# A change to a kernel

A Trainium2 kernel in raw Bass for eight cores. Each change is traced through the code before it is run; then its result is given, and at the end why.

## The inputs

From the reference program:

~~~python
kernel_name = 'mk_recurrent_d1_jaxref_2048_f9881f'
def setup_inputs(seed: int = 0):
    np.random.seed(seed)
    _w = jnp.asarray
    def _L0_attn_setup():
        import jax, jax.numpy as jnp
        import numpy as np
        H = 16
        KVH = 4
        D = 128
        HID = 2048
        EPS = 1e-06
        GROUPS = H // KVH
        def elu_plus_one(x):
            return jax.nn.elu(x) + 1.0
        def _repeat_kv(x, b, s):
            x = x.reshape(b, s, KVH, 1, D)
            x = jnp.broadcast_to(x, (b, s, KVH, GROUPS, D))
            return x.reshape(b, s, H * D)
        def _split_heads(x, b, s, nh):
            return x.reshape(b, s, nh, D).transpose(0, 2, 1, 3)
        key = jax.random.key(seed)
        ks = jax.random.split(key, 8)
        s = 0.02
        return {'hidden_states': jax.random.normal(ks[0], (2, 4096, HID), jnp.float32), 'Wq': jax.random.normal(ks[1], (H * D, HID), jnp.float32) * s, 'bq': jnp.zeros((H * D,), jnp.float32), 'Wk': jax.random.normal(ks[2], (KVH * D, HID), jnp.float32) * s, 'bk': jnp.zeros((KVH * D,), jnp.float32), 'Wv': jax.random.normal(ks[3], (KVH * D, HID), jnp.float32) * s, 'bv': jnp.zeros((KVH * D,), jnp.float32), 'Wo': jax.random.normal(ks[4], (HID, H * D), jnp.float32) * s}
    _L0_attn_in = _L0_attn_setup()
    def _L0_ffn_setup():
        import jax, jax.numpy as jnp
        import numpy as np
        @jax.custom_vjp
        def ste_sign(x):
            return jnp.sign(x)
        def _ste_fwd(x):
            return (jnp.sign(x), None)
        def _ste_bwd(_, g):
            return (g,)
        ste_sign.defvjp(_ste_fwd, _ste_bwd)
        D_MODEL = 2048
        D_HIDDEN = 8192
        key = jax.random.key(seed)
        k_x, k_up, k_dn = jax.random.split(key, 3)
        x = jax.random.normal(k_x, (2, 2048, D_MODEL), dtype=jnp.float32)
        up_weight = jax.random.normal(k_up, (D_HIDDEN, D_MODEL), dtype=jnp.float32) * 0.02
        down_weight = jax.random.normal(k_dn, (D_MODEL, D_HIDDEN), dtype=jnp.float32) * 0.02
        up_scale = jnp.ones((D_HIDDEN,), dtype=jnp.float32)
        down_scale = jnp.ones((D_MODEL,), dtype=jnp.float32)
        output_scale = jnp.ones((1,), dtype=jnp.float32)
        return {'x': x, 'up_weight': up_weight, 'down_weight': down_weight, 'up_scale': up_scale, 'down_scale': down_scale, 'output_scale': output_scale}
    _L0_ffn_in = _L0_ffn_setup()
    _d = {
        "L0_attn_hidden_states": _L0_attn_in["hidden_states"],
        "L0_attn_Wq": _L0_attn_in["Wq"],
        "L0_attn_bq": _L0_attn_in["bq"],
        "L0_attn_Wk": _L0_attn_in["Wk"],
        "L0_attn_bk": _L0_attn_in["bk"],
        "L0_attn_Wv": _L0_attn_in["Wv"],
        "L0_attn_bv": _L0_attn_in["bv"],
        "L0_attn_Wo": _L0_attn_in["Wo"],
        "L0_ffn_up_weight": _L0_ffn_in["up_weight"],
        "L0_ffn_down_weight": _L0_ffn_in["down_weight"],
        "L0_ffn_up_scale": _L0_ffn_in["up_scale"],
        "L0_ffn_down_scale": _L0_ffn_in["down_scale"],
        "L0_ffn_output_scale": _L0_ffn_in["output_scale"],
    }
    _x0 = _d["L0_attn_hidden_states"]
    _d["L0_attn_hidden_states"] = jax.random.normal(jax.random.fold_in(jax.random.key(seed), 1), (4, 4096, 2048), dtype=_x0.dtype)
    del _x0
    return _d
~~~

## The kernel

This version passes the check below.

~~~python
import numpy as np
from contextlib import ExitStack
import concourse.bass as bass
import concourse.mybir as mybir
from concourse.bass_utils import run_bass_kernel_spmd
F32 = mybir.dt.float32
BF16 = mybir.dt.bfloat16
AF = mybir.ActivationFunctionType
ALU = mybir.AluOpType
B, S, DM, H, KVH, DH = 4, 4096, 2048, 16, 4, 8192
KD = KVH * 128
DC = DM // 128
HC = DH // 128
G = H // KVH
T = S // 2
CT = 1024
NCH = T // CT
NSUB = S // 128
NOWN = T // 128
NG = DM // 512
TB = CT // 512
TT = CT // 128
NW = 6
NR = 4
UNITS = H + HC + HC
U0 = H
D0 = H + HC
NP = DM // 512
JQ = HC // 4
KB32 = 32768
def is_signed(u):
    return U0 <= u < UNITS
def is_query(u):
    return u % UNITS < U0
def query_loads(u):
    return sum(1 for v in range(u % NW, u + 1, NW) if is_query(v))
def sign_loads(u):
    return sum(1 for v in range(u % NW, u + 1, NW) if not is_query(v) and not is_signed(v))
def sign_stores(u):
    return sum(1 for v in range(u % NW, u + 1, NW) if is_signed(v))
def build():
    nc = bass.Bass("TRN2", target_bir_lowering=False)
    def ext(name, shape, kind="ExternalInput", dt=F32):
        return nc.dram_tensor(name, shape, dt, kind=kind)
    x_own = ext("x_own", [T, DM])
    x_oth = ext("x_oth", [T, DM])
    wq_pre = ext("wq_pre", [H, 128, DM])
    wo_pre = ext("wo_pre", [NP, 128, H * 512])
    up_pre = ext("up_pre", [HC, 128, DM])
    dn_pre = ext("dn_pre", [HC, 128, DM])
    wk_cm = ext("wk_cm", [128, DC * KD])
    wv_cm = ext("wv_cm", [128, DC * KD])
    bq_d = ext("bq_t", [128, H])
    bk_d = ext("bk_r", [1, KD])
    bv_d = ext("bv_r", [1, KD])
    us_d = ext("us_t", [128, HC])
    ds_d = ext("ds_r", [1, DM])
    os_d = ext("os_r", [1, 1])
    y_d = ext("y", [T, DM], "ExternalOutput")
    sgnS = ext("sgnS", [2 * HC, 128, DM], "Internal", BF16)
    xnS = ext("xnS", [128, DC * CT], "Internal", BF16)
    sS = ext("sS", [T // 128, NP, 128, 512], "Internal", BF16)
    with ExitStack() as top:
        def sem(name):
            return top.enter_context(nc.semaphore(name))
        def sb(name, shape, dt):
            return top.enter_context(nc.sbuf_tensor(name, shape, dt))
        ident = sb("ident", [128, 128], BF16)
        kvb = sb("kvb", [128, KD], BF16)
        ksbc = sb("ksbc", [128, KVH * 128], BF16)
        ksf = sb("ksf", [128, KVH], F32)
        ones_b = sb("ones_b", [128, 128], BF16)
        ceps5 = sb("ceps5", [128, 1], F32)
        ceps6 = sb("ceps6", [128, 1], F32)
        bq_t = sb("bq_tb", [128, H], F32)
        usc = sb("uscb", [128, HC], F32)
        os_bc = sb("os_bc", [128, 1], F32)
        bn24 = [sb(f"bn24_{i}", [128, 6 * NG], F32) for i in range(4)]
        mv = [sb(f"mv{i}", [128, 2], F32) for i in range(4)]
        lnv = [sb(f"lnv{i}", [128, 1], F32) for i in range(4)]
        rstd = [sb(f"rstd{i}", [128, 1], F32) for i in range(4)]
        negmr = [sb(f"negmr{i}", [128, 1], F32) for i in range(4)]
        wring = [sb(f"wring{i}", [128, DM], BF16) for i in range(NW)]
        raw_slab = sb("raw_slab", [128, NR * DM], BF16)
        big = sb("big", [128, 5 * KB32 // 2], BF16)
        def part(slab, byte0, nbytes, dt):
            piece = slab[:, byte0 // 2:(byte0 + nbytes) // 2]
            return piece if dt == BF16 else piece.bitcast(dt)
        def blk(k, byte0, nbytes, dt):
            return part(big, k * KB32 + byte0, nbytes, dt)
        raw = [part(raw_slab, i * 4096, 4096, BF16) for i in range(NR)]
        kb = [part(raw_slab, i * 2048, 2048, F32) for i in range(2)]
        ke = [part(raw_slab, 4096 + i * 2048, 2048, F32) for i in range(2)]
        sk_t = [part(raw_slab, 8192 + i * 1024, 1024, BF16) for i in range(2)]
        v_t = [part(raw_slab, 10240 + i * 1024, 1024, BF16) for i in range(2)]
        bk_bc = part(raw_slab, 12288, 2048, F32)
        bv_bc = part(raw_slab, 14336, 2048, F32)
        x_t = [blk(0, i * 8192, 8192, F32) for i in range(4)]
        xn_tm = [blk(1, i * 4096, 4096, BF16) for i in range(4)]
        xo = [blk(1, 16384 + i * 4096, 4096, BF16) for i in range(4)]
        wkb = blk(2, 0, 16384, BF16)
        wvb = blk(2, 16384, 16384, BF16)
        xn_first = blk(4, 0, KB32, BF16)
        xn_second_tmp = blk(3, 0, KB32, BF16)
        xn_second = blk(0, 0, KB32, BF16)
        xnT = [xn_first, xn_second]
        attn_t = blk(2, 0, KB32, BF16)
        wo_sl = [blk(3, i * 16384, 16384, BF16) for i in range(2)]
        e_q = [blk(1, i * 2048, 2048, F32) for i in range(4)]
        r_q = [blk(1, 8192 + i * 2048, 2048, F32) for i in range(4)]
        sq_t = [blk(1, 16384 + i * 1024, 1024, BF16) for i in range(4)]
        lnn = [blk(1, 20480 + i * 2048, 2048, F32) for i in range(2)]
        rec = [blk(1, 24576 + i * 2048, 2048, F32) for i in range(2)]
        s_st = [blk(1, 28672 + i * 1024, 1024, BF16) for i in range(4)]
        HBLK = [[0, 1, 2, 3], [4, 1, 2, 3]]
        def hid(c, j):
            return blk(HBLK[c][j // 16], (j % 16) * 2048, 2048, BF16)
        EBLK = [4, 0]
        dsb = [[blk(EBLK[c], i * 2048, 2048, F32) for i in range(2)] for c in range(2)]
        tb = [[blk(EBLK[c], 4096 + i * 2048, 2048, F32) for i in range(8)] for c in range(2)]
        s_ld = [[blk(EBLK[c], 20480 + i * 1024, 1024, BF16) for i in range(4)] for c in range(2)]
        x_ld = [[blk(EBLK[c], 24576 + i * 2048, 2048, F32) for i in range(4)] for c in range(2)]
        s_ld2 = [part(raw_slab, i * 1024, 1024, BF16) for i in range(4)]
        x_ld2 = [part(raw_slab, 4096 + i * 2048, 2048, F32) for i in range(4)]
        def gate_bufs(c, half):
            if c == 1 and half == 1:
                return s_ld2, x_ld2
            return s_ld[c], x_ld[c]
        with ExitStack() as pa:
            ps_tr = [pa.enter_context(nc.psum_tensor(f"ps_tr{i}", [128, DM], BF16))
                     for i in range(2)]
            ps_k = pa.enter_context(nc.psum_tensor("ps_k", [128, 512], F32))
            ps_v = pa.enter_context(nc.psum_tensor("ps_v", [128, 512], F32))
            ps_kv = pa.enter_context(nc.psum_tensor("ps_kv", [128, KD], F32))
            ps_ks = pa.enter_context(nc.psum_tensor("ps_ks", [128, KVH], F32))
        PS = [top.enter_context(nc.psum_tensor(f"psc{i}", [128, 512], F32)) for i in range(8)]
        RING = [PS[0:4], PS[4:8]]
        AUX = [PS[4:8], PS[0:4]]
        smalls_in = sem("smalls_in")
        ident_s = sem("ident_s")
        ones_s = sem("ones_s")
        wk_in = [sem(f"wk_in{i}") for i in range(4)]
        wv_in = [sem(f"wv_in{i}") for i in range(4)]
        x_in = [sem(f"x_in{i}") for i in range(4)]
        stats = sem("stats")
        aggr = sem("aggr")
        lnv_s = sem("lnv_s")
        rstd_s = sem("rstd_s")
        negmr_s = sem("negmr_s")
        xn_s = sem("xn_s")
        tr_s = sem("tr_s")
        fm_s = sem("fm_s")
        kps_s = sem("kps_s")
        vps_s = sem("vps_s")
        kb_s = sem("kb_s")
        kneg_s = sem("kneg_s")
        ke_s = sem("ke_s")
        sk_s = sem("sk_s")
        vt_s = sem("vt_s")
        kv_s = sem("kv_s")
        ksf_s = sem("ksf_s")
        kvb_s = sem("kvb_s")
        xn_out = sem("xn_out")
        xn_back = sem("xn_back")
        w_in = [sem(f"w_in{i}") for i in range(NW)]
        sg_in = [sem(f"sg_in{i}") for i in range(NW)]
        w_out = [sem(f"w_out{i}") for i in range(NW)]
        raw_in = [sem(f"raw_in{i}") for i in range(NR)]
        sgn_s = sem("sgn_s")
        unit_s = sem("unit_s")
        eq_s = sem("eq_s")
        rq_s = sem("rq_s")
        sq_s = sem("sq_s")
        nps_s = sem("nps_s")
        pm_s = sem("pm_s")
        lnn_s = sem("lnn_s")
        rec_s = sem("rec_s")
        attn_s = sem("attn_s")
        wo_in = [sem(f"wo_in{i}") for i in range(2)]
        wops_s = sem("wops_s")
        wev_s = sem("wev_s")
        s_out = [sem(f"s_out{i}") for i in range(4)]
        relu_s = sem("relu_s")
        dna_s = sem("dna_s")
        dsb_in = [sem(f"dsb_in{i}") for i in range(2)]
        s_in = [sem(f"s_in{i}") for i in range(4)]
        xr_in = [sem(f"xr_in{i}") for i in range(4)]
        tmul_s = sem("tmul_s")
        silu_s = sem("silu_s")
        gs_s = sem("gs_s")
        yadd_s = sem("yadd_s")
        y_out = [sem(f"y_out{i}") for i in range(8)]
        def xn_dst(st):
            if st < TT:
                return xn_first.rearrange("p (d t) -> p d t", d=DC)[:, :, st * 128:(st + 1) * 128]
            if st < NOWN:
                k = st - TT
                return xn_second_tmp.rearrange(
                    "p (d t) -> p d t", d=DC)[:, :, k * 128:(k + 1) * 128]
            return xo[st % 4].rearrange("p (d t) -> p d t", d=DC)
        def slot_free(e, u):
            if u >= NW:
                e.wait_ge(unit_s, u - NW + 1)
                if is_signed(u - NW):
                    e.wait_ge(w_out[u % NW], 16 * sign_stores(u - NW))
        def tensor_program(e):
            def transposes(st):
                e.wait_ge(xn_s, st + 1)
                if st == 0:
                    e.wait_ge(ident_s, 2)
                if st >= 2:
                    e.wait_ge(fm_s, st - 1)
                for dc in range(DC):
                    mm = e.transpose(ps_tr[st % 2][:, dc * 128:(dc + 1) * 128],
                                     xn_tm[st % 4][:, dc * 128:(dc + 1) * 128], ident[:])
                mm.then_inc(tr_s, 1)
            def kv_sum(st):
                p = st % 2
                e.wait_ge(sk_s, st + 1)
                e.wait_ge(vt_s, st + 1)
                if st == 0:
                    e.wait_ge(ones_s, 3)
                for kh in range(KVH):
                    first = st == 0 and kh == 0
                    final = st == NSUB - 1 and kh == KVH - 1
                    cols = slice(kh * 128, (kh + 1) * 128)
                    e.matmul(ps_kv[:, cols], sk_t[p][:, cols], v_t[p][:, cols],
                             start=first, stop=final, skip_group_check=True)
                    mm = e.matmul(ps_ks[:, kh:kh + 1], sk_t[p][:, cols], ones_b[:, 0:1],
                                  start=first, stop=final, skip_group_check=True)
                mm.then_inc(kv_s, 1)
            transposes(0)
            for st in range(NSUB):
                if st + 1 < NSUB:
                    transposes(st + 1)
                xd = xn_dst(st)
                e.wait_ge(fm_s, st + 1)
                if st >= 1:
                    e.wait_ge(kb_s, st)
                for dc in range(DC):
                    if st == 0 and dc % 4 == 0:
                        e.wait_ge(wk_in[dc // 4], 16)
                    mm = e.matmul(ps_k[:, :], xd[:, dc, :], wkb[:, dc * KD:(dc + 1) * KD],
                                  start=(dc == 0), stop=(dc == DC - 1))
                mm.then_inc(kps_s, 1)
                if st >= 1:
                    e.wait_ge(vt_s, st)
                for dc in range(DC):
                    if st == 0 and dc % 4 == 0:
                        e.wait_ge(wv_in[dc // 4], 16)
                    mm = e.matmul(ps_v[:, :], xd[:, dc, :], wvb[:, dc * KD:(dc + 1) * KD],
                                  start=(dc == 0), stop=(dc == DC - 1))
                mm.then_inc(vps_s, 1)
                if st >= 1:
                    kv_sum(st - 1)
            def weights_ready(c, u):
                g = c * UNITS + u
                if is_signed(g):
                    e.wait_ge(sgn_s, u - U0 + 1)
                elif is_query(g):
                    e.wait_ge(w_in[g % NW], 16 * query_loads(g))
                else:
                    e.wait_ge(sg_in[g % NW], 16 * sign_loads(g))
            def ring_unit(c, u):
                g = c * UNITS + u
                weights_ready(c, u)
                if u == 0 and c == 1:
                    e.wait_ge(xn_back, 16)
                if u < 2:
                    if c == 0:
                        e.wait_ge(fm_s, NSUB)
                    else:
                        e.wait_ge(tmul_s, 28)
                elif u - 2 < H:
                    e.wait_ge(rq_s, 2 * (c * H + u - 1))
                    e.wait_ge(eq_s, 2 * (c * H + u - 1))
                else:
                    e.wait_ge(relu_s, 2 * (c * HC + u - 1 - U0))
                for dc in range(DC):
                    for b in range(TB):
                        mm = e.matmul(RING[c][(u % 2) * 2 + b][:, :],
                                      wring[g % NW][:, dc * 128:(dc + 1) * 128],
                                      xnT[c][:, dc * CT + b * 512:dc * CT + (b + 1) * 512],
                                      start=(dc == 0), stop=(dc == DC - 1))
                mm.then_inc(unit_s, 1)
            def attn_tail(c, f):
                n = c * H + f
                kh = f // G
                cols = slice(kh * 128, (kh + 1) * 128)
                if f == 0 and c == 0:
                    e.wait_ge(kvb_s, 5)
                    e.wait_ge(kb_s, NSUB)
                    e.wait_ge(vt_s, NSUB)
                elif f == 0:
                    e.wait_ge(tmul_s, 32)
                for b in range(TB):
                    e.wait_ge(sq_s, 2 * n + b + 1)
                    if f >= 1:
                        e.wait_ge(lnn_s, 2 * (n - 1) + b + 1)
                    e.matmul(AUX[c][2 + b][:, :], ksbc[:, cols], sq_t[(f % 2) * 2 + b],
                             start=True, stop=True).then_inc(nps_s, 1)
                for b in range(TB):
                    if f >= 1:
                        e.wait_ge(attn_s, 2 * (n - 1) + b + 1)
                    e.matmul(AUX[c][b][:, :], kvb[:, cols], sq_t[(f % 2) * 2 + b],
                             start=True, stop=True).then_inc(pm_s, 1)
            def down_half(c, q, half):
                g = c * UNITS + D0 + q
                p, jq = q // JQ, q % JQ
                banks = AUX[c] if half == 0 else RING[c]
                if half == 0:
                    weights_ready(c, D0 + q)
                if p == 0:
                    e.wait_ge(relu_s, 2 * (c * HC + 4 * jq + 4))
                if jq == 0:
                    if p >= 1:
                        e.wait_ge(tmul_s, c * 32 + (p - 1) * 8 + half * 4 + 4)
                    elif half == 0:
                        e.wait_ge(wev_s, 32 * (c + 1))
                    else:
                        e.wait_ge(relu_s, 2 * HC * (c + 1))
                for jj in range(4):
                    j = jq * 4 + jj
                    h = hid(c, j)
                    for t in range(4):
                        col = (half * 4 + t) * 128
                        mm = e.matmul(banks[t][:, :], h[:, col:col + 128],
                                      wring[g % NW][:, jj * 512:(jj + 1) * 512],
                                      start=(j == 0), stop=(j == HC - 1))
                if half == 1:
                    mm.then_inc(unit_s, 1)
                elif jq == JQ - 1:
                    mm.then_inc(dna_s, 1)
            for c in range(NCH):
                for f in range(H):
                    ring_unit(c, f)
                    if c == 0 and f == 0:
                        kv_sum(NSUB - 1)
                    if f >= 1:
                        attn_tail(c, f - 1)
                ring_unit(c, U0)
                attn_tail(c, H - 1)
                ring_unit(c, U0 + 1)
                for nb in range(NP):
                    e.wait_ge(wo_in[nb % 2], 16 * (c * 2 + nb // 2 + 1))
                    for t in range(TT):
                        m = nb * TT + t
                        if m == 0:
                            e.wait_ge(attn_s, 2 * H * (c + 1))
                            e.wait_ge(lnn_s, 2 * H * (c + 1))
                        elif m >= 4:
                            e.wait_ge(wev_s, c * 32 + m - 3)
                        for h in range(H):
                            mm = e.matmul(AUX[c][m % 4][:, :],
                                          attn_t[:, h * CT + t * 128:h * CT + (t + 1) * 128],
                                          wo_sl[nb % 2][:, h * 512:(h + 1) * 512],
                                          start=(h == 0), stop=(h == H - 1))
                        mm.then_inc(wops_s, 1)
                for u in range(U0 + 2, D0):
                    ring_unit(c, u)
                for q in range(HC):
                    down_half(c, q, 0)
                    if q >= 1:
                        down_half(c, q - 1, 1)
                down_half(c, HC - 1, 1)
        def vector_program(e):
            def ln_stats(st):
                sl = st % 4
                e.wait_ge(x_in[sl], 16 * (st // 4 + 1))
                if st >= 4:
                    e.wait_ge(negmr_s, st - 3)
                    e.wait_ge(lnv_s, st - 3)
                for g in range(NG):
                    e.bn_stats(bn24[sl][:, g * 6:(g + 1) * 6],
                               x_t[sl][:, g * 512:(g + 1) * 512]).then_inc(stats, 1)
                e.wait_ge(stats, NG * (st + 1))
                e.bn_aggr(mv[sl][:], bn24[sl][:]).then_inc(aggr, 1)
            def ln_shift(st):
                sl = st % 4
                e.wait_ge(rstd_s, st + 1)
                if st >= 4:
                    e.wait_ge(xn_s, st - 3)
                e.scalar_tensor_tensor(negmr[sl][:], mv[sl][:, 0:1], -1.0, rstd[sl][:],
                                       ALU.mult, ALU.mult).then_inc(negmr_s, 1)
            def to_features(st):
                e.wait_ge(tr_s, st + 1)
                if st >= NOWN + 4:
                    e.wait_ge(vps_s, st - 3)
                e.tensor_copy(xn_dst(st), ps_tr[st % 2][:, :].rearrange(
                    "p (d t) -> p d t", d=DC)).then_inc(fm_s, 1)
            e.memset(ones_b[:], 1.0).then_inc(ones_s, 1)
            e.memset(ceps5[:], 1e-5).then_inc(ones_s, 1)
            e.memset(ceps6[:], 1e-6).then_inc(ones_s, 1)
            for st in range(3):
                ln_stats(st)
                ln_shift(st)
            to_features(0)
            for st in range(NSUB):
                p = st % 2
                if st + 1 < NSUB:
                    to_features(st + 1)
                if st + 3 < NSUB:
                    ln_stats(st + 3)
                e.wait_ge(kps_s, st + 1)
                if st == 0:
                    e.wait_ge(smalls_in, 16 * 5)
                if st >= 2:
                    e.wait_ge(sk_s, st - 1)
                e.tensor_tensor(kb[p], ps_k[:, :], bk_bc, ALU.add).then_inc(kb_s, 1)
                e.wait_ge(kb_s, st + 1)
                e.tensor_scalar_min(ke[p], kb[p], 0.0).then_inc(kneg_s, 1)
                if st + 3 < NSUB:
                    ln_shift(st + 3)
                e.wait_ge(ke_s, st + 1)
                if st >= 2:
                    e.wait_ge(kv_s, st - 1)
                e.scalar_tensor_tensor(sk_t[p], kb[p], 0.0, ke[p],
                                       ALU.max, ALU.add).then_inc(sk_s, 1)
                e.wait_ge(vps_s, st + 1)
                e.tensor_tensor(v_t[p], ps_v[:, :], bv_bc, ALU.add).then_inc(vt_s, 1)
            def q_act(c, f):
                n = c * H + f
                e.wait_ge(unit_s, c * UNITS + f + 1)
                for b in range(TB):
                    i = (f % 2) * 2 + b
                    if f >= 2:
                        e.wait_ge(sq_s, 2 * (n - 2) + b + 1)
                    if b == 1:
                        e.wait_ge(eq_s, 2 * n + 1)
                    e.tensor_scalar(r_q[i], RING[c][i][:, :], bq_t[:, f:f + 1], 0.0,
                                    ALU.add, ALU.max).then_inc(rq_s, 1)
                for b in range(TB):
                    i = (f % 2) * 2 + b
                    e.wait_ge(eq_s, 2 * n + 2 - b)
                    e.wait_ge(rq_s, 2 * n + b + 1)
                    if f >= 2:
                        e.wait_ge(pm_s, 2 * (n - 2) + b + 1)
                    e.scalar_tensor_tensor(sq_t[i], e_q[i], 1.0, r_q[i],
                                           ALU.min, ALU.add).then_inc(sq_s, 1)
            def attn_scale(c, f):
                n = c * H + f
                for b in range(TB):
                    e.wait_ge(rec_s, 2 * n + b + 1)
                    e.wait_ge(pm_s, 2 * n + b + 1)
                    e.tensor_tensor(attn_t[:, f * CT + b * 512:f * CT + (b + 1) * 512],
                                    AUX[c][b][:, :], rec[b], ALU.mult).then_inc(attn_s, 1)
            def relu(c, u):
                j = u - U0
                e.wait_ge(unit_s, c * UNITS + u + 1)
                if c == 1 and j == 0:
                    for k in range(8):
                        e.wait_ge(y_out[k], 16 * NP)
                if j == 16:
                    for k in range(4):
                        e.wait_ge(s_out[k], 16 * 8 * (c + 1))
                for b in range(TB):
                    e.tensor_scalar(hid(c, j)[:, b * 512:(b + 1) * 512],
                                    RING[c][(u % 2) * 2 + b][:, :], usc[:, j:j + 1], 0.0,
                                    ALU.mult, ALU.max).then_inc(relu_s, 1)
            def gate(c, p, half):
                grp = (c * NP + p) * 2 + half
                banks = AUX[c] if half == 0 else RING[c]
                if half == 0:
                    e.wait_ge(dna_s, c * NP + p + 1)
                    e.wait_ge(dsb_in[p % 2], 16 * (c * 2 + p // 2 + 1))
                else:
                    e.wait_ge(unit_s, c * UNITS + D0 + (p + 1) * JQ)
                for t in range(4):
                    k = half * 4 + t
                    if c * NP + p >= 1:
                        e.wait_ge(y_out[k], 16 * (c * NP + p))
                    e.tensor_tensor(tb[c][k], banks[t][:, :], dsb[c][p % 2],
                                    ALU.mult).then_inc(tmul_s, 1)
                for t in range(4):
                    k = half * 4 + t
                    e.wait_ge(silu_s, grp * 4 + t + 1)
                    e.wait_ge(s_in[t], 16 * (grp + 1))
                    e.tensor_tensor(tb[c][k], tb[c][k], gate_bufs(c, half)[0][t],
                                    ALU.mult).then_inc(gs_s, 1)
                for t in range(4):
                    k = half * 4 + t
                    e.wait_ge(gs_s, grp * 4 + t + 1)
                    e.wait_ge(xr_in[t], 16 * (grp + 1))
                    e.tensor_tensor(tb[c][k], tb[c][k], gate_bufs(c, half)[1][t],
                                    ALU.add).then_inc(yadd_s, 1)
            for c in range(NCH):
                for f in range(H):
                    q_act(c, f)
                    if c == 0 and f == 0:
                        e.wait_ge(kv_s, NSUB)
                        e.tensor_copy(kvb[:], ps_kv[:, :]).then_inc(kvb_s, 1)
                        e.tensor_copy(ksf[:], ps_ks[:, :]).then_inc(ksf_s, 1)
                        e.wait_ge(ksf_s, 1)
                        for kh in range(KVH):
                            e.tensor_scalar(ksbc[:, kh * 128:(kh + 1) * 128], ones_b[:],
                                            ksf[:, kh:kh + 1], None,
                                            ALU.mult).then_inc(kvb_s, 1)
                    if f >= 1:
                        attn_scale(c, f - 1)
                relu(c, U0)
                attn_scale(c, H - 1)
                for u in range(U0 + 1, D0):
                    relu(c, u)
                for p in range(NP):
                    gate(c, p, 0)
                    gate(c, p, 1)
        def scalar_program(e):
            def ln_rstd(st):
                sl = st % 4
                e.wait_ge(aggr, st + 1)
                if st >= 4:
                    e.wait_ge(negmr_s, st - 3)
                e.activation(lnv[sl][:], mv[sl][:, 1:2], AF.Ln, bias=ceps5[:]).then_inc(lnv_s, 1)
                e.wait_ge(lnv_s, st + 1)
                e.activation(rstd[sl][:], lnv[sl][:], AF.Exp, scale=-0.5).then_inc(rstd_s, 1)
            def ln_apply(st):
                sl = st % 4
                e.wait_ge(negmr_s, st + 1)
                if st >= 4:
                    e.wait_ge(tr_s, st - 3)
                e.activation(xn_tm[sl], x_t[sl], AF.Identity,
                             scale=rstd[sl][:], bias=negmr[sl][:]).then_inc(xn_s, 1)
            e.dma_start(bq_t[:], bq_d[:, :]).then_inc(smalls_in, 16)
            e.dma_start(usc[:], us_d[:, :]).then_inc(smalls_in, 16)
            e.dma_start(os_bc[:], os_d[0:1, :].broadcast_to([128, 1])).then_inc(smalls_in, 16)
            e.dma_start(bk_bc, bk_d[0:1, :].broadcast_to([128, KD])).then_inc(smalls_in, 16)
            e.dma_start(bv_bc, bv_d[0:1, :].broadcast_to([128, KD])).then_inc(smalls_in, 16)
            e.wait_ge(ones_s, 3)
            for st in range(3):
                ln_rstd(st)
                ln_apply(st)
            for st in range(NSUB):
                if st + 3 < NSUB:
                    ln_rstd(st + 3)
                e.wait_ge(kneg_s, st + 1)
                e.activation(ke[st % 2], ke[st % 2], AF.Exp).then_inc(ke_s, 1)
                if st + 3 < NSUB:
                    ln_apply(st + 3)
            def q_exp(c, f):
                n = c * H + f
                e.wait_ge(unit_s, c * UNITS + f + 1)
                if c == 0 and f == 0:
                    e.wait_ge(smalls_in, 16 * 5)
                for b in (1, 0):
                    i = (f % 2) * 2 + b
                    if f >= 2:
                        e.wait_ge(sq_s, 2 * (n - 2) + b + 1)
                    if b == 0:
                        e.wait_ge(rq_s, 2 * n + 1)
                    e.activation(e_q[i], RING[c][i][:, :], AF.Exp,
                                 bias=bq_t[:, f:f + 1]).then_inc(eq_s, 1)
            def recip(c, f):
                n = c * H + f
                for b in range(TB):
                    e.wait_ge(nps_s, 2 * n + b + 1)
                    if n >= 1:
                        e.wait_ge(rec_s, 2 * (n - 1) + b + 1)
                    e.activation(lnn[b], AUX[c][2 + b][:, :], AF.Ln,
                                 bias=ceps6[:]).then_inc(lnn_s, 1)
                for b in range(TB):
                    e.wait_ge(lnn_s, 2 * n + b + 1)
                    if n >= 1:
                        e.wait_ge(attn_s, 2 * (n - 1) + b + 1)
                    e.activation(rec[b], lnn[b], AF.Exp, scale=-1.0).then_inc(rec_s, 1)
            def sign(u):
                r = u - U0
                e.wait_ge(raw_in[r % NR], 16 * (r // NR + 1))
                slot_free(e, u)
                e.sign(wring[u % NW][:], raw[r % NR]).then_inc(sgn_s, 1)
            def silu(c, p, half):
                grp = (c * NP + p) * 2 + half
                for t in range(4):
                    k = half * 4 + t
                    e.wait_ge(tmul_s, grp * 4 + t + 1)
                    e.activation(tb[c][k], tb[c][k], AF.Silu, scale=os_bc[:]).then_inc(silu_s, 1)
            for c in range(NCH):
                for f in range(H):
                    q_exp(c, f)
                    if f >= 1:
                        recip(c, f - 1)
                    if c == 0 and f + NW >= U0:
                        sign(f + NW)
                recip(c, H - 1)
                if c == 0:
                    sign(U0 + NW)
                    sign(U0 + 1 + NW)
                for m in range(NP * TT):
                    i = c * 32 + m
                    e.wait_ge(wops_s, i + 1)
                    if i >= 4:
                        e.wait_ge(s_out[m % 4], 16 * (i // 4))
                    e.copy(s_st[m % 4], AUX[c][m % 4][:, :]).then_inc(wev_s, 1)
                if c == 0:
                    for u in range(U0 + 2 + NW, D0 + NW):
                        sign(u)
                for q in range(HC):
                    if q % JQ == JQ - 2:
                        silu(c, q // JQ, 0)
                    if c == 0 and q + NW < HC:
                        sign(D0 + q + NW)
                    if q % JQ == JQ - 1:
                        silu(c, q // JQ, 1)
        def gpsimd_program(e):
            def w_load(c, f):
                g = c * UNITS + f
                slot_free(e, g)
                e.dma_start(wring[g % NW][:], wq_pre[f, :, :]).then_inc(w_in[g % NW], 16)
            def wo_load(c, nb):
                if nb >= 2:
                    e.wait_ge(wops_s, c * 32 + (nb - 1) * TT)
                elif c == 0:
                    e.wait_ge(xn_out, 16)
                    e.wait_ge(vps_s, NOWN)
                else:
                    e.wait_ge(unit_s, UNITS)
                e.dma_start(wo_sl[nb % 2], wo_pre[nb, :, :]).then_inc(wo_in[nb % 2], 16)
            def raw_load(r):
                if r >= NR:
                    e.wait_ge(sgn_s, r - NR + 1)
                else:
                    e.wait_ge(kv_s, NSUB)
                src = up_pre[r, :, :] if r < HC else dn_pre[r - HC, :, :]
                e.dma_start(raw[r % NR], src).then_inc(raw_in[r % NR], 16)
            for i in range(4):
                cols = slice(i * 4 * KD, (i + 1) * 4 * KD)
                e.dma_start(wkb[:, cols], wk_cm[:, cols]).then_inc(wk_in[i], 16)
            e.memset(ident[:], 0.0).then_inc(ident_s, 1)
            e.wait_ge(ident_s, 1)
            e.affine_select(out=ident[:], in_=ident[:], compare_op=ALU.not_equal,
                            fill=1.0, base=0, pattern=[[-1, 128]],
                            channel_multiplier=1).then_inc(ident_s, 1)
            for i in range(4):
                cols = slice(i * 4 * KD, (i + 1) * 4 * KD)
                e.dma_start(wvb[:, cols], wv_cm[:, cols]).then_inc(wv_in[i], 16)
            e.wait_ge(fm_s, 8)
            for f in range(NW):
                w_load(0, f)
            wo_load(0, 0)
            wo_load(0, 1)
            for r in range(NR):
                raw_load(r)
            for f in range(NW, H):
                w_load(0, f)
            for r in range(NR, NR + 8):
                raw_load(r)
            wo_load(0, 2)
            wo_load(0, 3)
            for r in range(NR + 8, 2 * HC):
                raw_load(r)
            for f in range(NW + 2):
                w_load(1, f)
            wo_load(1, 0)
            for f in range(NW + 2, NW + 6):
                w_load(1, f)
            wo_load(1, 1)
            for f in range(NW + 6, H):
                w_load(1, f)
            wo_load(1, 2)
            wo_load(1, 3)
        def sync_program(e):
            def x_load(st):
                sl = st % 4
                src = x_own if st < NOWN else x_oth
                r0 = (st % NOWN) * 128
                if st >= 4:
                    e.wait_ge(xn_s, st - 3)
                    e.wait_ge(aggr, st - 3)
                e.dma_start(x_t[sl], src[r0:r0 + 128, :]).then_inc(x_in[sl], 16)
            def sign_store(u):
                e.wait_ge(sgn_s, u - U0 + 1)
                e.dma_start(sgnS[u - U0, :, :], wring[u % NW][:]).then_inc(w_out[u % NW], 16)
            def sign_load(u):
                g = UNITS + u
                slot_free(e, g)
                e.wait_ge(w_out[u % NW], 16 * sign_stores(u))
                e.dma_start(wring[g % NW][:], sgnS[u - U0, :, :]).then_inc(sg_in[g % NW], 16)
            def unit_step(c, u):
                if c == 0:
                    sign_store(u)
                else:
                    sign_load(u)
            def s_store(c, m):
                nb, t = m // TT, m % TT
                e.wait_ge(wev_s, c * 32 + m + 1)
                e.dma_start(sS[c * TT + t, nb, :, :], s_st[m % 4]).then_inc(s_out[m % 4], 16)
            def rows(c, half, t):
                r0 = c * CT + (half * 4 + t) * 128
                return slice(r0, r0 + 128)
            def gate_loads(c, p, half):
                grp = (c * NP + p) * 2 + half
                cols = slice(p * 512, (p + 1) * 512)
                if p == 0 and half == 0:
                    e.wait_ge(unit_s, c * UNITS + D0)
                    for k in range(4):
                        e.wait_ge(s_out[k], 16 * 8 * (c + 1))
                if half == 0:
                    if c * NP + p >= 2:
                        e.wait_ge(tmul_s, (c * NP + p - 1) * 8)
                    e.dma_start(dsb[c][p % 2],
                                ds_d[0:1, cols].broadcast_to([128, 512])).then_inc(
                                    dsb_in[p % 2], 16)
                sl, xl = gate_bufs(c, half)
                before = grp if c == 0 or grp == 8 else grp - 1
                if before >= 1:
                    e.wait_ge(yadd_s, before * 4)
                for t in range(4):
                    e.dma_start(sl[t], sS[c * TT + half * 4 + t, p, :, :]).then_inc(
                        s_in[t], 16)
                    e.dma_start(xl[t], x_own[rows(c, half, t), cols]).then_inc(
                        xr_in[t], 16)
            def y_stores(c, p, half):
                grp = (c * NP + p) * 2 + half
                cols = slice(p * 512, (p + 1) * 512)
                for t in range(4):
                    k = half * 4 + t
                    e.wait_ge(yadd_s, grp * 4 + t + 1)
                    e.dma_start(y_d[rows(c, half, t), cols], tb[c][k]).then_inc(y_out[k], 16)
            x_load(0)
            e.wait_ge(wk_in[1], 16)
            x_load(1)
            e.wait_ge(wk_in[3], 16)
            x_load(2)
            e.wait_ge(wv_in[1], 16)
            x_load(3)
            e.wait_ge(wv_in[3], 16)
            for st in range(NSUB):
                if st == NOWN:
                    e.wait_ge(fm_s, NOWN)
                    e.dma_start(xnS[:, :], xn_second_tmp).then_inc(xn_out, 16)
                if st + 4 < NSUB:
                    x_load(st + 4)
            for c in range(NCH):
                for u in range(U0, U0 + 8):
                    unit_step(c, u)
                for m in range(NP * TT):
                    s_store(c, m)
                for u in range(U0 + 8, D0):
                    unit_step(c, u)
                for q in range(HC):
                    p, jq = q // JQ, q % JQ
                    unit_step(c, D0 + q)
                    if jq == 6 and p >= 1:
                        y_stores(c, p - 1, 0)
                        if c == 0:
                            gate_loads(c, p - 1, 1)
                    if jq == 9 and p >= 1:
                        y_stores(c, p - 1, 1)
                    if jq == 12:
                        gate_loads(c, p, 0)
                        if c == 1:
                            gate_loads(c, p, 1)
                    if c == 0 and q == HC - 4:
                        e.wait_ge(unit_s, D0 + 3 * JQ + 4)
                        e.dma_start(xn_second, xnS[:, :]).then_inc(xn_back, 16)
                y_stores(c, NP - 1, 0)
                if c == 0:
                    gate_loads(c, NP - 1, 1)
                y_stores(c, NP - 1, 1)
            for k in range(8):
                e.wait_ge(y_out[k], 16 * NP * NCH)
        with nc.Block() as block:
            block.tensor(tensor_program)
            block.vector(vector_program)
            block.scalar(scalar_program)
            block.gpsimd(gpsimd_program)
            block.sync(sync_program)
    return nc
def _host_layout(inputs):
    x = np.asarray(inputs["L0_attn_hidden_states"])
    Wq = np.asarray(inputs["L0_attn_Wq"])
    Wo = np.asarray(inputs["L0_attn_Wo"])
    up = np.asarray(inputs["L0_ffn_up_weight"])
    dn = np.asarray(inputs["L0_ffn_down_weight"])
    shared = dict(
        wq_pre=np.ascontiguousarray(
            Wq.reshape(H, 128, DC, 128).transpose(0, 3, 2, 1).reshape(H, 128, DM)),
        wo_pre=np.ascontiguousarray(
            Wo.reshape(NP, 512, H, 128).transpose(0, 3, 2, 1).reshape(NP, 128, H * 512)),
        up_pre=np.ascontiguousarray(
            up.reshape(HC, 128, DC, 128).transpose(0, 3, 2, 1).reshape(HC, 128, DM)),
        dn_pre=np.ascontiguousarray(
            dn.T.reshape(JQ, 4, 128, NP, 512).transpose(3, 0, 2, 1, 4).reshape(HC, 128, DM)),
        wk_cm=np.ascontiguousarray(
            np.asarray(inputs["L0_attn_Wk"]).T.reshape(DC, 128, KD)
            .transpose(1, 0, 2).reshape(128, DC * KD)),
        wv_cm=np.ascontiguousarray(
            np.asarray(inputs["L0_attn_Wv"]).T.reshape(DC, 128, KD)
            .transpose(1, 0, 2).reshape(128, DC * KD)),
        bq_t=np.ascontiguousarray(np.asarray(inputs["L0_attn_bq"]).reshape(H, 128).T),
        bk_r=np.ascontiguousarray(np.asarray(inputs["L0_attn_bk"]).reshape(1, KD)),
        bv_r=np.ascontiguousarray(np.asarray(inputs["L0_attn_bv"]).reshape(1, KD)),
        us_t=np.ascontiguousarray(
            np.asarray(inputs["L0_ffn_up_scale"]).reshape(HC, 128).T),
        ds_r=np.ascontiguousarray(
            np.asarray(inputs["L0_ffn_down_scale"]).reshape(1, DM)),
        os_r=np.ascontiguousarray(
            np.asarray(inputs["L0_ffn_output_scale"]).reshape(1, 1)),
    )
    in_maps = []
    for c in range(2 * B):
        b, h = c // 2, c % 2
        m = dict(shared)
        m["x_own"] = np.ascontiguousarray(x[b, h * T:(h + 1) * T])
        m["x_oth"] = np.ascontiguousarray(x[b, (1 - h) * T:(2 - h) * T])
        in_maps.append(m)
    return in_maps
def kernel(**inputs):
    in_maps = _host_layout(inputs)
    nc = build()
    res = run_bass_kernel_spmd(nc, in_maps, core_ids=list(range(2 * B)))
    y = np.empty((B, S, DM), dtype=np.float32)
    for c in range(2 * B):
        b, h = c // 2, c % 2
        y[b, h * T:(h + 1) * T] = res.results[c]["y"]
    return y
~~~

## The check

Each version is built for the chip and then run in the instruction-level simulator with its race detector on. The run must end, and the outputs must be finite and agree with the reference within bounds. A version can fail by a data race, a semaphore race, a deadlock, NaN or inf, wrong values, a read of memory that it has not written, or a refusal by the build. The simulator fills memory that was never written with NaN and refuses most reads of bytes that still belong to an earlier tile.

## Change 1, to the kernel above

~~~diff
--- before.py
+++ after.py
@@ -122,8 +122,14 @@
         x_ld = [[blk(EBLK[c], 24576 + i * 2048, 2048, F32) for i in range(4)] for c in range(2)]
         s_ld2 = [part(raw_slab, i * 1024, 1024, BF16) for i in range(4)]
         x_ld2 = [part(raw_slab, 4096 + i * 2048, 2048, F32) for i in range(4)]
-        def gate_bufs(c, half):
-            if c == 1 and half == 1:
+        def own_bufs(c, p, half):
+            return half == 1 and (c == 1 or p == NP - 1)
+        def gate_count(c, p, half):
+            own = own_bufs(c, p, half)
+            return sum(1 for g in range((c * NP + p) * 2 + half + 1)
+                       if own_bufs(g // (2 * NP), g // 2 % NP, g % 2) == own)
+        def gate_bufs(c, p, half):
+            if own_bufs(c, p, half):
                 return s_ld2, x_ld2
             return s_ld[c], x_ld[c]
         with ExitStack() as pa:
@@ -145,6 +151,7 @@
         stats = sem("stats")
         aggr = sem("aggr")
         lnv_s = sem("lnv_s")
+        warm_s = sem("warm_s")
         rstd_s = sem("rstd_s")
         negmr_s = sem("negmr_s")
         xn_s = sem("xn_s")
@@ -183,8 +190,8 @@
         relu_s = sem("relu_s")
         dna_s = sem("dna_s")
         dsb_in = [sem(f"dsb_in{i}") for i in range(2)]
-        s_in = [sem(f"s_in{i}") for i in range(4)]
-        xr_in = [sem(f"xr_in{i}") for i in range(4)]
+        s_in = [sem(f"s_in{i}") for i in range(8)]
+        xr_in = [sem(f"xr_in{i}") for i in range(8)]
         tmul_s = sem("tmul_s")
         silu_s = sem("silu_s")
         gs_s = sem("gs_s")
@@ -231,7 +238,7 @@
                 mm.then_inc(kv_s, 1)
             transposes(0)
             for st in range(NSUB):
-                if st + 1 < NSUB:
+                if 1 <= st < NSUB - 1:
                     transposes(st + 1)
                 xd = xn_dst(st)
                 e.wait_ge(fm_s, st + 1)
@@ -243,6 +250,8 @@
                     mm = e.matmul(ps_k[:, :], xd[:, dc, :], wkb[:, dc * KD:(dc + 1) * KD],
                                   start=(dc == 0), stop=(dc == DC - 1))
                 mm.then_inc(kps_s, 1)
+                if st == 0:
+                    transposes(1)
                 if st >= 1:
                     e.wait_ge(vt_s, st)
                 for dc in range(DC):
@@ -391,10 +400,12 @@
             e.memset(ones_b[:], 1.0).then_inc(ones_s, 1)
             e.memset(ceps5[:], 1e-5).then_inc(ones_s, 1)
             e.memset(ceps6[:], 1e-6).then_inc(ones_s, 1)
-            for st in range(3):
+            ln_stats(0)
+            ln_shift(0)
+            to_features(0)
+            for st in range(1, 3):
                 ln_stats(st)
                 ln_shift(st)
-            to_features(0)
             for st in range(NSUB):
                 p = st % 2
                 if st + 1 < NSUB:
@@ -459,6 +470,8 @@
                                     ALU.mult, ALU.max).then_inc(relu_s, 1)
             def gate(c, p, half):
                 grp = (c * NP + p) * 2 + half
+                o = 4 if own_bufs(c, p, half) else 0
+                landed = gate_count(c, p, half)
                 banks = AUX[c] if half == 0 else RING[c]
                 if half == 0:
                     e.wait_ge(dna_s, c * NP + p + 1)
@@ -474,14 +487,14 @@
                 for t in range(4):
                     k = half * 4 + t
                     e.wait_ge(silu_s, grp * 4 + t + 1)
-                    e.wait_ge(s_in[t], 16 * (grp + 1))
-                    e.tensor_tensor(tb[c][k], tb[c][k], gate_bufs(c, half)[0][t],
+                    e.wait_ge(s_in[o + t], 16 * landed)
+                    e.tensor_tensor(tb[c][k], tb[c][k], gate_bufs(c, p, half)[0][t],
                                     ALU.mult).then_inc(gs_s, 1)
                 for t in range(4):
                     k = half * 4 + t
                     e.wait_ge(gs_s, grp * 4 + t + 1)
-                    e.wait_ge(xr_in[t], 16 * (grp + 1))
-                    e.tensor_tensor(tb[c][k], tb[c][k], gate_bufs(c, half)[1][t],
+                    e.wait_ge(xr_in[o + t], 16 * landed)
+                    e.tensor_tensor(tb[c][k], tb[c][k], gate_bufs(c, p, half)[1][t],
                                     ALU.add).then_inc(yadd_s, 1)
             for c in range(NCH):
                 for f in range(H):
@@ -526,6 +539,7 @@
             e.dma_start(bk_bc, bk_d[0:1, :].broadcast_to([128, KD])).then_inc(smalls_in, 16)
             e.dma_start(bv_bc, bv_d[0:1, :].broadcast_to([128, KD])).then_inc(smalls_in, 16)
             e.wait_ge(ones_s, 3)
+            e.activation(rec[0][:, 0:1], ceps5[:], AF.Ln).then_inc(warm_s, 1)
             for st in range(3):
                 ln_rstd(st)
                 ln_apply(st)
@@ -647,13 +661,13 @@
             wo_load(0, 3)
             for r in range(NR + 8, 2 * HC):
                 raw_load(r)
-            for f in range(NW + 2):
+            for f in range(NW + 4):
                 w_load(1, f)
             wo_load(1, 0)
-            for f in range(NW + 2, NW + 6):
+            for f in range(NW + 4, NW + 7):
                 w_load(1, f)
             wo_load(1, 1)
-            for f in range(NW + 6, H):
+            for f in range(NW + 7, H):
                 w_load(1, f)
             wo_load(1, 2)
             wo_load(1, 3)
@@ -699,15 +713,18 @@
                     e.dma_start(dsb[c][p % 2],
                                 ds_d[0:1, cols].broadcast_to([128, 512])).then_inc(
                                     dsb_in[p % 2], 16)
-                sl, xl = gate_bufs(c, half)
-                before = grp if c == 0 or grp == 8 else grp - 1
+                sl, xl = gate_bufs(c, p, half)
+                o = 4 if own_bufs(c, p, half) else 0
+                before = grp - 1 if own_bufs(c, p, half) or (c == 1 and p >= 1) else grp
                 if before >= 1:
                     e.wait_ge(yadd_s, before * 4)
+                if own_bufs(c, p, half):
+                    e.wait_ge(sgn_s, 2 * HC)
                 for t in range(4):
                     e.dma_start(sl[t], sS[c * TT + half * 4 + t, p, :, :]).then_inc(
-                        s_in[t], 16)
+                        s_in[o + t], 16)
                     e.dma_start(xl[t], x_own[rows(c, half, t), cols]).then_inc(
-                        xr_in[t], 16)
+                        xr_in[o + t], 16)
             def y_stores(c, p, half):
                 grp = (c * NP + p) * 2 + half
                 cols = slice(p * 512, (p + 1) * 512)
@@ -741,20 +758,18 @@
                     unit_step(c, D0 + q)
                     if jq == 6 and p >= 1:
                         y_stores(c, p - 1, 0)
-                        if c == 0:
+                        if not own_bufs(c, p - 1, 1):
                             gate_loads(c, p - 1, 1)
                     if jq == 9 and p >= 1:
                         y_stores(c, p - 1, 1)
                     if jq == 12:
                         gate_loads(c, p, 0)
-                        if c == 1:
+                        if own_bufs(c, p, 1):
                             gate_loads(c, p, 1)
                     if c == 0 and q == HC - 4:
                         e.wait_ge(unit_s, D0 + 3 * JQ + 4)
                         e.dma_start(xn_second, xnS[:, :]).then_inc(xn_back, 16)
                 y_stores(c, NP - 1, 0)
-                if c == 0:
-                    gate_loads(c, NP - 1, 1)
                 y_stores(c, NP - 1, 1)
             for k in range(8):
                 e.wait_ge(y_out[k], 16 * NP * NCH)
~~~

### Trace

1. Hunks, in the diff's order.
- `own_bufs`, `gate_count`, `gate_bufs(c, p, half)`: with grp = (c*4+p)*2+half, the groups using `s_ld2`/`x_ld2` (raw_slab bytes 0–12287) become 7, 9, 11, 13, 15; group 7 is new.
- New semaphore `warm_s`; `s_in` and `xr_in` grow from 4 to 8.
- Tensor: `transposes(1)` moves behind the K matmuls of st=0.
- Vector: `to_features(0)` moves ahead of `ln_stats(1)`.
- `gate`: waits on `s_in[o + t]`, `xr_in[o + t]` at `16 * landed`.
- Scalar: new `activation(rec[0][:, 0:1], ceps5[:], AF.Ln)`, incrementing `warm_s`.
- GpSimd: chunk-1 `w_load` groups become 0–9, 10–12, 13–15 around `wo_load`.
- `gate_loads`: new `before`, a wait `sgn_s >= 128`, offset `o`.
- Sync loop: group 7 loads at q=60; the tail `gate_loads(c, NP - 1, 1)` is removed with its `yadd_s >= 28` wait.

2. Counts. Own groups 7, 9, 11, 13, 15 give `landed` 1..5 on semaphores 4–7. Groups 0–6 give 1..7, and 8, 10, 12, 14 give 8..11 on semaphores 0–3. Sync issue order: group 0 at q=12, 1 at q=22, 2 at q=28, 3 at 38, 4 at 44, 5 at 54, 6 and 7 at 60; chunk 1 issues 8,9 at q=12, 10,11 at 28, 12,13 at 44, 14,15 at 60. Each set is issued in ascending order, one DMA of 16 per semaphore per group. The counts match.

3. Can two DMAs be in flight on one semaphore? `yadd_s >= 4k` means group k-1 has finished its adds, after its waits on `s_in` and `xr_in`.
- Groups 1–6: `before = grp`, the previous group is consumed.
- Group 7: `before` = 6, first use of semaphores 4–7.
- Group 8: `before` = 8, `yadd_s >= 32`, covering 6.
- Group 9: `before` = 8, group 7 consumed.
- Group 10: `before` = 9, `yadd_s >= 36`, group 8 consumed; group 11: 40, group 9 consumed; group 15: 56, group 13 consumed.
The same waits guard the buffer reuse: the `gs_s` multiplies precede the adds through `e.wait_ge(gs_s, grp * 4 + t + 1)`. The removed wait at 28 protected `s_ld[0]`, which group 7 no longer writes.

4. Group 7 writes raw_slab bytes 0–4095 (`raw[0]`) and 4096–12287 (`raw[1]`, `raw[2]`) while chunk 0 is running. The last readers are the signs; there are 2*HC = 128, r = 0..127. `e.wait_ge(sgn_s, 2 * HC)` covers them all, and each sign waited on its `raw_in`, so the raw DMAs have landed too. Is the wait reachable at q=60? `sign(143)` is issued at scalar q=57 and needs `unit_s >= 138` and `w_out[5]` for `sign_store(137)`, issued by sync at q=57. Units up to D0+57 need `tmul_s` 20 and 24 (groups 4, 5), whose loads were issued at q=44 and 54. `yadd_s >= 24` was already met for group 6 one call earlier. No cycle. The source `sS` was covered by the `s_out` waits of group 0 on the same queue.

5. Sync after q=60: the `xn_second` load waits on `unit_s >= 132`, unchanged; `y_stores(0, 3, 1)` waits on `yadd_s` 29..32, which needs only group 7's loads, already issued. Do removed accesses expose block 4? `relu(1, U0)` writes `hid(1, 0)` there after `y_out[k] >= 64`, which follows every add of chunk 0. Closed.

6. Prologue order. Vector: `to_features(0)` waits on `tr_s >= 1`, from `transposes(0)`, which needs `xn_s >= 1` and `ident_s >= 2`. `ln_apply(0)` needs `negmr_s >= 1` from `ln_shift(0)`, issued earlier. `ident_s` comes from GpSimd with no outside wait. Tensor: K matmuls of st=0 need `fm_s >= 1`, available; `transposes(1)` needs `xn_s >= 2`, from `ln_stats(1)`/`ln_shift(1)`, which follow `to_features(0)`. Vector's loop at st=0: `to_features(1)` needs `tr_s >= 2`, which depends on the K matmuls, `wk_in` and `xn_s >= 2`. At st=1, `transposes(2)` writes `ps_tr[0]` after `fm_s >= 1`. `tr_s` and `fm_s` keep their order. No deadlock.

7. GpSimd reorder. `w_load(1, f)` has g = 144+f and waits on `unit_s >= 139+f`. f=9 needs 148, meaning units 144..147 (heads 0..3 of chunk 1), whose weights were loaded earlier on the queue. `wo_load(1, 0)` waits on `unit_s >= 144`, already met. f=12 needs 151, f=15 needs 154; none depends on `wo_in`, which tensor first awaits after unit 161. Closed.

8. The added activation. It reads `ceps5` after `e.wait_ge(ones_s, 3)`; fp32 SBUF in and out, [128,1], legal on ScalarE; Ln(1e-5) is finite. `rec[0] = blk(1, 24576, 2048, F32)`, so it writes block 1 bytes 24576–24579. Aliases: `xo[i] = blk(1, 16384 + i * 4096, 4096)`, so `xo[2]` spans 24576–28671. `warm_s` is incremented and never waited on.

9. Who touches those bytes next? `to_features(18)` on VectorE writes `xo[2]` (18 % 4 = 2, st ≥ NOWN). Its wait is `tr_s >= 19`; `transposes(18)` waits on `xn_s >= 19`, incremented by `ln_apply(18)` on ScalarE. So the question is whether a later ScalarE completion implies that the warm activation completed. The Trainium skill, page "PSUM — Partial Sum Buffer", states that ScalarE's queue is strict FIFO and that engine-attached semaphore updates fire on instruction completion. The Trainium skill, page "ScalarE: Activation LUTs", states that back-to-back ACTIVATEs overlap by about 93 ns, so adjacent instructions are not fenced; that matters for an immediate read-after-write.

10. Between the warm write and `ln_apply(18)` lie self-waits on later ScalarE instructions: `ln_rstd(0)` issues its Ln right after the warm activation, then `e.wait_ge(lnv_s, 1)` holds the queue until that Ln completes. On a strict FIFO engine the earlier activation has run through the same pipe ahead of it. The chain is warm write, `lnv_s` increment of the next activation, scalar program, `xn_s >= 19`, `tr_s >= 19`, the write of `xo[2]`. The neighbour `ln_rstd(0)` writes `lnv[0]` and reads `mv[0]`, `ceps5`; no bytes shared with the warm write apart from a common read. An explicit statement that ScalarE completes in order: the Trainium skill does not say, so a residue of doubt stays here. The later write of `rec[0]` in `recip(0, 0)` is on ScalarE itself, far downstream, and overwrites all 512 columns before `attn_scale` reads them after `rec_s`.

11. Space: SBUF and PSUM allocations are unchanged. Nine semaphores are added to roughly one hundred, under the 256 on the core, of which some are reserved.

12. Weighing. Counts, buffer reuse and wait cycles close in steps 2–7. The riskiest new accesses are group 7's DMAs into raw_slab, closed by `e.wait_ge(sgn_s, 2 * HC)`, and the warm write aliasing `xo[2]`, ordered through later ScalarE increments and `e.wait_ge(xn_s, st + 1)`. If anything fails, it is a data race on that alias. The forecast is a pass.

Verdict before the run: it passes the check (chance of passing: 77 in 100).

### Result

The version passed the check. It also gave the right result on a Trainium2 chip.

## Why change 1 passed

A near version failed with a semaphore race:

~~~text
SemaphoreRace: DVE (I-14743) waits for semaphore $180 s_in0 >= 112, which can be met by SP (I-18168) (incremented it to 112) and also by SP (I-18178) (incremented it to 128): on hardware the wait may pass after either.
~~~

From that version to this one:

~~~diff
--- before.py
+++ after.py
@@ -125,4 +125,8 @@
         def own_bufs(c, p, half):
             return half == 1 and (c == 1 or p == NP - 1)
+        def gate_count(c, p, half):
+            own = own_bufs(c, p, half)
+            return sum(1 for g in range((c * NP + p) * 2 + half + 1)
+                       if own_bufs(g // (2 * NP), g // 2 % NP, g % 2) == own)
         def gate_bufs(c, p, half):
             if own_bufs(c, p, half):
@@ -187,6 +191,6 @@
         dna_s = sem("dna_s")
         dsb_in = [sem(f"dsb_in{i}") for i in range(2)]
-        s_in = [sem(f"s_in{i}") for i in range(4)]
-        xr_in = [sem(f"xr_in{i}") for i in range(4)]
+        s_in = [sem(f"s_in{i}") for i in range(8)]
+        xr_in = [sem(f"xr_in{i}") for i in range(8)]
         tmul_s = sem("tmul_s")
         silu_s = sem("silu_s")
@@ -467,4 +471,6 @@
             def gate(c, p, half):
                 grp = (c * NP + p) * 2 + half
+                o = 4 if own_bufs(c, p, half) else 0
+                landed = gate_count(c, p, half)
                 banks = AUX[c] if half == 0 else RING[c]
                 if half == 0:
@@ -482,5 +488,5 @@
                     k = half * 4 + t
                     e.wait_ge(silu_s, grp * 4 + t + 1)
-                    e.wait_ge(s_in[t], 16 * (grp + 1))
+                    e.wait_ge(s_in[o + t], 16 * landed)
                     e.tensor_tensor(tb[c][k], tb[c][k], gate_bufs(c, p, half)[0][t],
                                     ALU.mult).then_inc(gs_s, 1)
@@ -488,5 +494,5 @@
                     k = half * 4 + t
                     e.wait_ge(gs_s, grp * 4 + t + 1)
-                    e.wait_ge(xr_in[t], 16 * (grp + 1))
+                    e.wait_ge(xr_in[o + t], 16 * landed)
                     e.tensor_tensor(tb[c][k], tb[c][k], gate_bufs(c, p, half)[1][t],
                                     ALU.add).then_inc(yadd_s, 1)
@@ -709,4 +715,5 @@
                                     dsb_in[p % 2], 16)
                 sl, xl = gate_bufs(c, p, half)
+                o = 4 if own_bufs(c, p, half) else 0
                 before = grp - 1 if own_bufs(c, p, half) or (c == 1 and p >= 1) else grp
                 if before >= 1:
@@ -716,7 +723,7 @@
                 for t in range(4):
                     e.dma_start(sl[t], sS[c * TT + half * 4 + t, p, :, :]).then_inc(
-                        s_in[t], 16)
+                        s_in[o + t], 16)
                     e.dma_start(xl[t], x_own[rows(c, half, t), cols]).then_inc(
-                        xr_in[t], 16)
+                        xr_in[o + t], 16)
             def y_stores(c, p, half):
                 grp = (c * NP + p) * 2 + half
~~~

The weak point is group 7 (c=0, p=3, half 1). Sync now issues its loads at q=60, straight after group 6's, and both sit behind `yadd_s >= 24`, so nothing makes group 7 wait until group 6's loads are consumed.

In the near version both groups incremented `s_in[t]`. Group 6's wait `16 * (grp + 1)` is 112. The message names I-18168 (to 112) and I-18178 (to 128). At 16 per group in ascending issue order, these are the `s_in[0]` loads of groups 6 and 7.

The rule comes from the message and from the Trainium skill, "DMA: Bandwidth & Descriptors": when two DMAs in flight share a semaphore and the wait for the earlier one does not count the later one, the later one's early engine completions can fill the count; the page gives each in-flight buffer its own semaphore.

Here `s_in[o + t]` and `xr_in[o + t]` put groups 7, 9, 11, 13, 15 on semaphores 4–7, and `gate_count` gives their waits as 16×1..5. The other groups use 0–3 at 16×1..11. Within each set `e.wait_ge(yadd_s, before * 4)` holds a load until the previous group of that set has finished its adds.

The kernel before the change shared `s_in[t]` the same way between groups 8 and 9, both behind `yadd_s >= 32`. No `yadd_s` wait separated that pair. Why the check did not report groups 8 and 9 is not shown. The split gives them separate semaphores too.

The trace in hindsight. Steps 2 and 3 decided it: they counted `landed` per semaphore set and closed the question of two DMAs on one semaphore group by group, which is the fault the near version shows. Step 4 closed the raw_slab reuse with `sgn_s >= 128`. Step 10 rested on a guess, flagged as such: that a later ScalarE increment implies the warm write into `xo[2]`'s bytes has completed. The race detector accepted that chain and the chip run gave the right result; whether ScalarE completes in order in general stays unsettled. Step 12 ranked that alias as the likeliest failure, while the fault shown nearby was the shared semaphore.

To carry over. When a change issues a load earlier into its own buffer, so that it can be in flight with the previous group's load, and the previous group's wait does not count it, check that it also increments its own semaphore and that the consumer's wait counts only the loads on that semaphore.
